# A change to a kernel

A Trainium2 kernel in Tile. Each change is traced through the code before it is run; then its result is given, and at the end why.

## The inputs

The reference program's inputs, by name, type and shape:

~~~text
L0_attn_x: float32 [16, 512, 128]
L0_attn_Wq: float32 [128, 128]
L0_attn_bq: float32 [128]
L0_attn_Wk: float32 [128, 128]
L0_attn_bk: float32 [128]
L0_attn_Wv: float32 [128, 128]
L0_attn_bv: float32 [128]
L0_attn_Wo: float32 [128, 128]
L0_attn_bo: float32 [128]
L0_ffn_gate_w: float32 [8, 128]
L0_ffn_w1: float32 [8, 512, 128]
L0_ffn_w2: float32 [8, 128, 512]
L0_ffn_w3: float32 [8, 512, 128]
~~~

## The kernel

This version passes the check below. Lines that stand in the diff are not repeated here, as marked.

~~~python
import math
from contextlib import ExitStack
import concourse.bass as bass
import concourse.tile as tile
from concourse import mybir
from concourse._compat import with_exitstack
from concourse.masks import make_identity
F32 = mybir.dt.float32
F32R = mybir.dt.float32r
BF16 = mybir.dt.bfloat16
AF = mybir.ActivationFunctionType
ALU = mybir.AluOpType
AX = mybir.AxisListType
P = 128
NHEADS = 16
DK = 8
NG = 4
# ... lines 18 to 25 stand in the diff
DEN_MIN = 1e-9
JITTER2 = 0.02
@with_exitstack
def post_ln_layer(
    ctx: ExitStack,
    tc: tile.TileContext,
    x: bass.AP,
    wqT: bass.AP,
    bq: bass.AP,
    wkT: bass.AP,
    bk: bass.AP,
    wvT: bass.AP,
    bv: bass.AP,
    woT: bass.AP,
    bo: bass.AP,
    gateT: bass.AP,
    w1T: bass.AP,
    w2T: bass.AP,
    w3T: bass.AP,
    out: bass.AP,
):
    nc = tc.nc
    B, L, D = x.shape
    E, F = w1T.shape[1], w1T.shape[2]
    NT = L // P
    NFC = F // P
    SCALE = 1.0 / math.sqrt(DK)
    assert D == P and L == 512 and NT == 4
    const = ctx.enter_context(tc.tile_pool(name="const", bufs=1))
    work = ctx.enter_context(tc.tile_pool(name="work", bufs=2))
    small = ctx.enter_context(tc.tile_pool(name="small", bufs=2))
# ... lines 57 to 70 stand in the diff
    def load_x(b):
        xt = work.tile([P, NT, D], F32, tag="xt", name=f"xt{b}", bufs=3)
        nc.sync.dma_start(xt, x[b].rearrange("(p t) d -> p t d", t=NT))
        xts[b] = xt
    load_x(0)
    dense = const.tile([P, 4, D], F32, name="dense")
    for i, w in enumerate((wqT, wkT, wvT, woT)):
        nc.sync.dma_start(dense[:, i, :], w)
    gate = const.tile([P, E], F32, name="gate")
    nc.sync.dma_start(gate, gateT)
    bvb = const.tile([P, D], F32, name="bvb")
    nc.sync.dma_start(bvb, bv.partition_broadcast(P))
    bob = const.tile([P, D], F32, name="bob")
    nc.sync.dma_start(bob, bo.partition_broadcast(P))
    bqk = const.tile([P, 2], F32, name="bqk")
    for i, bias in enumerate((bq, bk)):
        nc.sync.dma_start(bqk[:, i : i + 1], bias.rearrange("(d o) -> d o", o=1))
    NOPS = 3
    qts, kts, mts = [], [], []
    for i in range(NOPS):
        qts.append(const.tile([P, 2, L], F32R, name=f"qt{i}"))
        kts.append(const.tile([P, 2, L], F32R, name=f"kt{i}"))
        mts.append(const.tile([P, 2, L], BF16, name=f"mt{i}"))
    ones_b = const.tile([P, P], BF16, name="ones_b")
    nc.gpsimd.memset(ones_b, 1.0)
    ident_b = const.tile([P, P], BF16, name="ident_b")
    nc.vector.tensor_copy(ident_b, ident)
    keymask = const.tile([P, 1], F32, name="keymask")
    nc.vector.memset(keymask, 1.0)
    nc.vector.memset(keymask[0:1, :], 0.0)
    vaugs = []
    for i in range(2):
        va = const.tile([P, NT, NHEADS, HV], F32, name=f"vaug{i}")
        nc.gpsimd.memset(va, 0.0)
        nc.gpsimd.memset(va[:, :, :, 16:18], 2.0)
        nc.vector.tensor_scalar(
            va[:, 0, :, 17:18], va[:, 0, :, 17:18], keymask, None, ALU.mult
        )
        vaugs.append(va)
    revidx = const.tile([P, E], F32, name="revidx")
    for e in range(E):
        nc.vector.memset(revidx[:, e : e + 1], float(E - e))
    mhalf = const.tile([P, NT], F32, name="mhalf")
    nc.vector.memset(mhalf, -0.5)
    WROW = 2 * F + NFC * D
    wcat = dram.tile([E * P, WROW], F32, name="wcat")
    def concat_weights():
        rows = wcat.rearrange("(e p) c -> p e c", p=P)
# ... lines 119 to 128 stand in the diff
        before, before, pattern=[[1, P]], compare_op=ALU.is_gt, fill=0.0, base=0,
        channel_multiplier=-1,
    )
    zeros = const.tile([P, 512], F32, name="zeros")
    nc.gpsimd.memset(zeros, 0.0)
    ones = const.tile([P, P], F32, name="ones")
    nc.gpsimd.memset(ones, 1.0)
    ones8 = const.tile([P, E], F32, name="ones8")
    nc.vector.memset(ones8, 1.0)
    zero8 = const.tile([P, E], F32, name="zero8")
# ... lines 139 to 145 stand in the diff
    pidx_i = const.tile([P, 1], mybir.dt.int32, name="pidx_i")
    nc.gpsimd.iota(pidx_i, pattern=[[0, 1]], base=0, channel_multiplier=1)
    pidx = const.tile([P, 1], F32, name="pidx")
# ... lines 149 to 155 stand in the diff
        for t in range(NT):
            nc.vector.bn_stats(st[:, t, :], z[:, t, :])
            if t % 2 == 1:
                yield None
        for t in range(NT):
            nc.vector.bn_aggr(mv[:, t, :], st[:, t, :])
        rs = small.tile([P, NT], F32, tag="lnrs", name=f"lnrs{tag}")
        nc.vector.tensor_scalar_add(rs, mv[:, :, 1], LN_EPS)
        nc.gpsimd.tensor_tensor(rs, rs, mhalf, ALU.pow)
        yield None
        yield None
        off = small.tile([P, NT], F32, tag="lnoff", name=f"lnoff{tag}")
        nc.vector.scalar_tensor_tensor(off, mv[:, :, 0], -1.0, rs, ALU.mult, ALU.mult)
        for t in range(NT):
            nc.scalar.activation(
                dst[:, t, :], z[:, t, :], AF.Identity, bias=off[:, t : t + 1],
# ... lines 172 to 182 stand in the diff
        xTs[b] = xT
        qkrows[b] = [
            dram.tile([NHEADS, HR, L], F32, tag=f"{n}row", name=f"{n}row{b}") for n in "qk"
# ... lines 186 to 193 stand in the diff
            nc.vector.scalar_tensor_tensor(
                lo, qk, bqk[:, i : i + 1], hi.bitcast(F32), ALU.add, ALU.subtract
            )
            for r, src in enumerate(((hi, lo, lo, hi), (hi, lo, hi, lo))[i]):
                nc.sync.dma_start(rows[:, DK * r : DK * r + DK, :], src.bitcast(F32))
    def values(b):
        yield ONE
        xt, xT = xts.pop(b), xTs.pop(b)
        xb = work.tile([P, NT, D], F32, tag="xb", name=f"xb{b}", bufs=3)
        nc.gpsimd.tensor_tensor(
# ... lines 204 to 215 stand in the diff
            bvb.rearrange("p (h d) -> p h d", d=DK).unsqueeze(1).to_broadcast([P, NT, NHEADS, DK]),
            ALU.add,
        )
        nc.gpsimd.tensor_copy(va[:, 1:NT, :, DK : 2 * DK], va[:, 1:NT, :, 0:DK])
        nc.vector.tensor_scalar(
            va[:, 0, :, DK : 2 * DK], va[:, 0, :, 0:DK], keymask, None, ALU.mult
        )
        xbs[b], vas[b] = xb, va
    def operands(b, half):
        return tuple(o[(2 * b + half) % NOPS] for o in (qts, kts, mts))
    def load_operands(b, half):
        for o, rows in zip(operands(b, half), qkrows[b]):
            nc.sync.dma_start(
                o.bitcast(F32),
                rows[8 * half : 8 * half + 8, :, :].rearrange("(s j) r l -> (j r) s l", j=4),
            )
    def maxima(b, n):
        half, s, t, m = n // 16, n // 8 % 2, n // 2 % 4, 1 - n % 2
# ... lines 234 to 248 stand in the diff
        pc = small.tile([P, NT, 4, NPC, 2], BF16, tag="pc", name=f"pc{b}_{half}")
        for r in range(NPC):
            nc.vector.tensor_copy(pc[:, :, :, r, :], nm)
            if r < NPC - 1:
                rest = small.tile([P, NT, 4, 2], F32, tag="rest", name=f"rest{b}_{half}_{r}")
                nc.vector.tensor_tensor(rest, nm, pc[:, :, :, r, :], ALU.subtract)
# ... lines 255 to 263 stand in the diff
        mT = work.tile([n, L], BF16, tag="mT", name=f"mT{b}_{half}", bufs=1)
        nc.scalar.copy(mT, pm[0:n, 0:L])
        mt = operands(b, half)[2]
        for j in range(4):
# ... lines 268 to 278 stand in the diff
                if first:
                    nc.tensor.matmul(
                        pc[:, u, :], ones_b[at : at + NPC, :], mt[at : at + NPC, g % 2, :],
                        start=True, stop=False,
                    )
                else:
                    nc.tensor.matmul(
                        pc[:, u, :], kt[at : at + HR, g % 2, c * P : (c + 1) * P],
                        qt[at : at + HR, g % 2, :], start=False, stop=True,
# ... lines 288 to 308 stand in the diff
            oTs[b, g] = oT
    def after_attention(b, grp):
        at = work.tile([P, NT, D], F32, tag="at", name=f"at{b}", bufs=1)
# ... lines 312 to 318 stand in the diff
        n = NT * NHEADS
        heads = aw.rearrange("p t h r -> p (t h) r")
        nc.vector.scalar_tensor_tensor(
            heads[:, :, 17], heads[:, :, 16], DEN_MIN, heads[:, :, 17], ALU.mult, ALU.max
        )
        den = small.tile([P, n, 2], F32, tag="den", name=f"den{b}")
        nc.vector.reciprocal(den, heads[:, :, 16:18])
        yield None
        both = work.tile([P, n, 2, DK], F32, tag="both", name=f"both{b}", bufs=1)
        nc.vector.tensor_tensor(
            both,
            heads[:, :, 0:16].rearrange("p h (s d) -> p h s d", d=DK),
            den.unsqueeze(3).to_broadcast([P, n, 2, DK]),
            ALU.mult,
        )
        nc.gpsimd.tensor_tensor(
            at.rearrange("p t (h d) -> p (t h) d", d=DK), both[:, :, 0, :], both[:, :, 1, :], ALU.add
# ... lines 336 to 352 stand in the diff
        )
# ... lines 354 to 376 stand in the diff
            self.oh = group.tile([P, SPG, 2 * NT, E], F32, tag="oh", name=f"oh{g}")
            self.count = zero8
    xgs = []
    for i in range(2):
        xgs.append(dram.tile([E * CAP, D], F32, name=f"xg{i}", bufs=1))
    CLEARS = 8
    def clear(i, part):
        rows = E * CAP // CLEARS
        wide = rows * D // P
        nc.sync.dma_start(
            xgs[i][part * rows : (part + 1) * rows, :]
            .rearrange("(p r) d -> p (r d)", p=P).rearrange("p (n c) -> p n c", c=512),
# ... lines 389 to 402 stand in the diff
        oh = grp.oh[:, i, :, :].rearrange("p (s t) e -> p s t e", s=2)
        ix = small.tile([P, 2, NT], F32, tag="ix", name=f"ix{b}")
        wide = [P, NT, E]
        for s in range(2):
            yield None
            if s == 1:
                nc.vector.scalar_tensor_tensor(
                    lg[:, 1, :, :], oh[:, 0, :, :], -BIG, lg[:, 0, :, :], ALU.mult, ALU.add
                )
            nc.vector.tensor_reduce(mx[:, s, :], lg[:, s, :, :], AX.X, ALU.max)
            eq = small.tile(wide, F32, tag="eq", name=f"eq{b}_{s}")
            nc.vector.tensor_tensor(
                eq, lg[:, s, :, :], mx[:, s, :].unsqueeze(2).to_broadcast(wide), ALU.is_equal
            )
            nc.vector.tensor_tensor(eq, eq, revidx.unsqueeze(1).to_broadcast(wide), ALU.mult)
            nc.vector.tensor_reduce(ix[:, s, :], eq, AX.X, ALU.max)
            nc.vector.tensor_tensor(
                oh[:, s, :, :], eq, ix[:, s, :].unsqueeze(2).to_broadcast(wide), ALU.is_equal
            )
        yield None
        ab = small.tile(wide, F32, tag="ab", name=f"ab{b}")
        nc.vector.scalar_tensor_tensor(
            ab, lg[:, 0, :, :], -1.0, lg[:, 0, :, :], ALU.mult, ALU.max
        )
        fac = small.tile([P, 2, NT, E], F32, tag="fac", name=f"fac{b}")
        for s in range(2):
            nc.vector.tensor_tensor(
                fac[:, s, :, :], ab, mx[:, s, :].unsqueeze(2).to_broadcast(wide), ALU.max
            )
        yield None
        dif = small.tile([P, 2 * NT, E], F32, tag="dif", name=f"dif{b}")
        nc.vector.tensor_tensor(
            dif,
            mx.rearrange("p s t -> p (s t)").unsqueeze(2).to_broadcast([P, 2 * NT, E]),
            lg.rearrange("p s t e -> p (s t) e"),
            ALU.subtract,
        )
        keep = small.tile([P, 2 * NT, E], F32, tag="keep", name=f"keep{b}")
        nc.vector.scalar_tensor_tensor(
            keep, fac.rearrange("p s t e -> p (s t) e"), JITTER2, dif, ALU.mult, ALU.is_ge
        )
        ez = small.tile([P, 2 * NT, E], F32, tag="ez", name=f"ez{b}")
        nc.scalar.activation(ez, dif, AF.Exp, scale=-1.0)
        yield None
        nc.vector.tensor_tensor(ez, ez, keep, ALU.mult)
        sm = small.tile([P, 2 * NT], F32, tag="sm", name=f"sm{b}")
        nc.vector.tensor_reduce(sm, ez, AX.X, ALU.add)
        nc.vector.reciprocal(sm, sm)
        nc.vector.scalar_tensor_tensor(
            ez, oh.rearrange("p s t e -> p (s t) e"), 0.5,
            sm.unsqueeze(2).to_broadcast([P, 2 * NT, E]), ALU.mult, ALU.mult,
        )
        nc.vector.tensor_reduce(
            grp.wts[:, i, :, :], ez.rearrange("p (s t) e -> p s t e", s=2), AX.X, ALU.add
        )
        sel = small.tile(wide, F32, tag="sel", name=f"sel{b}")
        nc.vector.tensor_tensor(sel, oh[:, 0, :, :], oh[:, 1, :, :], ALU.add)
# ... lines 460 to 468 stand in the diff
        rank = small.tile([P, NT + 1, E], F32, tag="rank", name=f"rank{b}")
        nc.vector.tensor_copy(rank[:, 0, :], grp.count)
        for t in range(NT):
            nc.vector.tensor_tensor(
                rank[:, t + 1, :], rank[:, t, :], pre[:, 1, t, :], ALU.add
            )
        grp.count = rank[:, NT, :]
        full = small.tile(wide, F32, tag="full", name=f"full{b}")
        nc.vector.tensor_tensor(
            full, rank[:, 0:NT, :], pre[:, 0, :, :], ALU.add
        )
        yield None
        own = small.tile([P, 2, NT, E], F32, tag="own", name=f"own{b}")
        for s in range(2):
# ... lines 483 to 489 stand in the diff
            for s in range(2):
# ... lines 491 to 506 stand in the diff
        end = small.tile([P, E], F32, tag="pl_end", name=f"pl_end{g}")
        nc.vector.tensor_tensor_scan(end, ones8, num, 0.0, ALU.mult, ALU.add)
# ... lines 509 to 636 stand in the diff
            for s in range(2):
# ... lines 638 to 644 stand in the diff
        xr = work.tile([P, NT, D], F32, tag="xr", name=f"xr{b}", bufs=1)
        nc.sync.dma_start(xr.rearrange("p t d -> p (t d)"), grp.x1[i])
        z = work.tile([P, NT, D], F32, tag="z", name=f"z2_{b}")
        for t in range(NT):
            w = grp.wts[:, i, :, t : t + 1]
            nc.vector.scalar_tensor_tensor(
                z[:, t, :], yt[:, 0, t, :], w[:, 0, :], xr[:, t, :], ALU.mult, ALU.add
            )
            nc.vector.scalar_tensor_tensor(
                z[:, t, :], yt[:, 1, t, :], w[:, 1, :], z[:, t, :], ALU.mult, ALU.add
            )
            if t % 2 == 1:
                yield None
        y = work.tile([P, NT, D], F32, tag="y", name=f"y{b}", bufs=1)
        yield from layernorm(y, z, f"f{b}")
        nc.sync.dma_start(out[b].rearrange("(p t) d -> p t d", t=NT), y)
# ... lines 661 to 667 stand in the diff
            self.gen = gen
# ... lines 669 to 674 stand in the diff
    def call(f, *args):
        yield None
        f(*args)
    for b in range(B):
        at = UNITS * b
        if b > 0:
            start(at - UNITS + 5, call(load_operands, b, 0))
            start(at - UNITS + 20, call(load_operands, b, 1))
            start(at - UNITS + 3, values(b))
        if b > 1:
            start(at - 2 * UNITS + 8, call(load_x, b))
            start(at - 2 * UNITS + 22, project(b))
    start(-LEAD + 1, call(load_x, 1))
    start(-LEAD + 4, project(1))
    start(-LEAD + 8, values(0))
    for part in range(CLEARS):
        start(-8 + 5 * part, call(clear, 0, part))
        start(2 * UNITS + 8 * part, call(clear, 1, part))
# ... lines 693 to 711 stand in the diff
            if ahead:
                pm = maxima(*divmod(turn + LEAD, UNITS))
            if now:
                exponentials(b, n, next(unit))
            if ahead:
                reduce_maxima(*pm)
                if (turn + LEAD) % 16 == 15:
                    gen = put_maxima((turn + LEAD) // UNITS, (turn + LEAD) % UNITS // 16)
                    active.insert(0, Steps(gen))
            while late:
# ... lines 722 to 732 stand in the diff
                    last_final = turn
# ... lines 734 to 746 stand in the diff
                        continue
# ... lines 748 to 761 stand in the diff
    ):
        everything()
def kernel(**inputs):
    import numpy as np
    import concourse.bacc as bacc
    from concourse.bass_utils import run_bass_kernel_spmd
    def lay(a, *perm):
        a = np.asarray(a)
        return np.ascontiguousarray(a.transpose(perm) if perm else a)
    g = {k: np.asarray(v) for k, v in inputs.items()}
    E, F, D = g["L0_ffn_w1"].shape
    laid = {
        "x": lay(g["L0_attn_x"]),
        "wqT": lay(g["L0_attn_Wq"], 1, 0), "bq": lay(g["L0_attn_bq"]),
        "wkT": lay(g["L0_attn_Wk"], 1, 0), "bk": lay(g["L0_attn_bk"]),
        "wvT": lay(g["L0_attn_Wv"], 1, 0), "bv": lay(g["L0_attn_bv"]),
        "woT": lay(g["L0_attn_Wo"], 1, 0), "bo": lay(g["L0_attn_bo"]),
        "gateT": lay(g["L0_ffn_gate_w"], 1, 0),
        "w1T": lay(g["L0_ffn_w1"], 2, 0, 1),
        "w2T": lay(g["L0_ffn_w2"].reshape(E, D, F // P, P), 3, 0, 2, 1),
        "w3T": lay(g["L0_ffn_w3"], 2, 0, 1),
    }
    nc = bacc.Bacc("TRN2", target_bir_lowering=False, num_devices=1)
    arrays, args = {}, []
    for name, a in laid.items():
        arrays[f"in_{name}"] = a
        args.append(
            nc.dram_tensor(f"in_{name}", a.shape, mybir.dt.from_np(a.dtype), kind="ExternalInput").ap()
        )
    args.append(nc.dram_tensor("out_0", laid["x"].shape, F32, kind="ExternalOutput").ap())
    with tile.TileContext(nc) as tc:
        post_ln_layer(tc, *args)
    r = run_bass_kernel_spmd(nc, [arrays], core_ids=[0])
    return r.results[0]["out_0"]
~~~

## The check

Each version is built for the chip and then run in the instruction-level simulator with its race detector on. The run must end, and the outputs must be finite and agree with the reference within bounds. A version can fail by a data race, a semaphore race, a deadlock, NaN or inf, wrong values, a read of memory that it has not written, or a refusal by the build. The simulator fills memory that was never written with NaN and refuses most reads of bytes that still belong to an earlier tile. Tile gives a tile its slot at its first write; tiles of one tag take their slots in the order in which the code first writes them, while other ready work may be reordered; a deadlock over slots is found when the kernel is built.

## Change 1, to the kernel above

~~~diff
--- before.py
+++ after.py
@@ -18,8 +18,8 @@
 HR = 32
 NPC = 3
 HV = 32
-SPG = 4
-NTOK = 256
+GROUPS = (3, 4, 4, 3, 2)
+SPG = max(GROUPS)
 BIG = 3.0e38
 LEAD = 20
 LN_EPS = 1e-5
@@ -57,14 +57,41 @@
     ps = ctx.enter_context(tc.tile_pool(name="ps", bufs=1, space=bass.MemoryType.PSUM))
     group = ctx.enter_context(tc.tile_pool(name="group", bufs=3))
     dram = ctx.enter_context(tc.tile_pool(name="dram", bufs=2, space=bass.MemoryType.DRAM))
-    homes = {"psc": ["psc"], "pmx": ["pmx", "psc"], "ph": ["ph"], "av": ["av"], "one": ["one"]}
-    def psum(kind, name, dtype=F32):
-        home = homes[kind]
-        home.append(home.pop(0))
-        shape = [P, 512] if kind in ("av", "one") else [P, 2, 512]
-        if dtype == BF16:
-            shape[-1] *= 2
-        return ps.tile(shape, dtype, tag=home[-1], name=name)
+    banks = ps.tile([P, 8, 512], F32, name="banks")
+    AV = 7
+    freed = {k: 0 for k in range(AV)}
+    held = []
+    dealt = [0]
+    def age(*ks):
+        return min(dealt[0] - freed[k] if k in freed else -1 for k in ks)
+    def take(k):
+        del freed[k]
+        return k
+    def release(*ks):
+        for k in ks:
+            assert k not in freed
+            freed[k] = dealt[0]
+    def pair_free():
+        return any(age(k, k + 1) >= 0 for k in (0, 2, 4))
+    def take_pair():
+        k = max((0, 2, 4), key=lambda k: age(k, k + 1))
+        assert age(k, k + 1) >= 0
+        return take(k), take(k + 1)
+    def pair(ks):
+        return banks[:, ks[0] : ks[1] + 1, :]
+    def one(dtype=F32):
+        def worth(k):
+            return age(k, k ^ 1) - 800 if k < 6 else min(age(k), 800)
+        k = max(sorted(freed), key=worth)
+        held.append(take(k))
+        bank = banks[:, k, :]
+        return bank if dtype == F32 else bank.bitcast(dtype)
+    def mm(out, lhsT, rhs, start=True, stop=True):
+        nc.tensor.matmul(out, lhsT, rhs, start=start, stop=stop)
+        dealt[0] += 2 * rhs.shape[-1]
+    def turned(out, src, identity):
+        nc.tensor.transpose(out, src, identity)
+        dealt[0] += P
     ident = const.tile([P, P], F32, name="ident")
     make_identity(nc, ident)
     xts = {}
@@ -119,10 +146,11 @@
         nc.sync.dma_start(rows[:, :, 0:F], w1T)
         nc.sync.dma_start(rows[:, :, F : 2 * F], w3T)
         nc.sync.dma_start(rows[:, :, 2 * F : WROW], w2T.rearrange("p e c d -> p e (c d)"))
+    def tiles_of(cap):
+        return 2 * cap // P + E - 1
     CAP = SPG * L
-    JT = CAP // NTOK
-    KT = 2 * CAP // NTOK + E - 1
-    SUB = NTOK // P
+    JT = CAP // P
+    KT = tiles_of(CAP)
     before = const.tile([P, P], F32, name="before")
     nc.gpsimd.memset(before, 1.0)
     nc.gpsimd.affine_select(
@@ -139,7 +167,7 @@
     nc.vector.memset(zero8, 0.0)
     edge = const.tile([P, JT], F32, name="edge")
     for j in range(JT):
-        nc.vector.memset(edge[:, j : j + 1], float(j * NTOK))
+        nc.vector.memset(edge[:, j : j + 1], float(j * P))
     kidx = const.tile([P, KT], F32, name="kidx")
     for k in range(KT):
         nc.vector.memset(kidx[:, k : k + 1], float(k))
@@ -149,7 +177,7 @@
     nc.vector.tensor_copy(pidx, pidx_i)
     def transposed(dst, src_tiles):
         for t, s in enumerate(src_tiles):
-            nc.tensor.transpose(dst[:, t * P : (t + 1) * P], s, ident)
+            turned(dst[:, t * P : (t + 1) * P], s, ident)
     def layernorm(dst, z, tag):
         st = small.tile([P, NT, 6], F32, tag="lnst", name=f"lnst{tag}")
         mv = small.tile([P, NT, 2], F32, tag="lnmv", name=f"lnmv{tag}")
@@ -172,11 +200,14 @@
                 scale=rs[:, t : t + 1],
             )
     ONE = "one"
+    PAIR = "pair"
+    TURN = "turn"
+    SCORE = 680
     qkrows, xTs, vas, xbs, nms, oTs = {}, {}, {}, {}, {}, {}
     def project(b):
         xt = xts[b]
         yield ONE
-        pt = psum("one", f"pxT{b}")
+        pt = one()
         transposed(pt, [xt[:, t, :] for t in range(NT)])
         xT = work.tile([P, L], F32, tag="xT", name=f"xT{b}", bufs=3)
         nc.scalar.copy(xT, pt)
@@ -186,8 +217,8 @@
         ]
         for i, rows in enumerate(qkrows[b]):
             yield ONE
-            qk = psum("one", f"pqk{b}_{i}")
-            nc.tensor.matmul(qk, dense[:, i, :], xT, start=True, stop=True)
+            qk = one()
+            mm(qk, dense[:, i, :], xT)
             hi = work.tile([P, L], F32R, tag=f"hi{i}", name=f"hi{i}_{b}", bufs=1)
             nc.scalar.activation(hi, qk, AF.Identity, bias=bqk[:, i : i + 1])
             lo = work.tile([P, L], F32R, tag=f"lo{i}", name=f"lo{i}_{b}", bufs=1)
@@ -204,12 +235,9 @@
             xb, xt, bob.unsqueeze(1).to_broadcast([P, NT, D]), ALU.add
         )
         va = vaugs[b % 2]
-        pv = psum("one", f"pv{b}")
-        for t in range(NT):
-            nc.tensor.matmul(
-                pv[:, t * D : (t + 1) * D], xT[:, t * P : (t + 1) * P], dense[:, 2, :],
-                start=True, stop=True,
-            )
+        pv = one()
+        for t in range(NT):
+            mm(pv[:, t * D : (t + 1) * D], xT[:, t * P : (t + 1) * P], dense[:, 2, :])
         nc.vector.tensor_tensor(
             va[:, :, :, 0:DK],
             pv.rearrange("p (t h d) -> p t h d", t=NT, d=DK),
@@ -234,15 +262,18 @@
         qt, kt, _ = operands(b, half)
         if n % 16 == 0:
             nms[b, half] = small.tile([P, NT, 2, 4], F32, tag="nm", name=f"nm{b}_{half}")
-        pm = psum("pmx", f"pmx{b}_{n}")
+        ks = take_pair()
+        pm = pair(ks)
         for u in range(2):
             at = slice(HR * (2 * m + u), HR * (2 * m + u + 1))
             nc.tensor.matmul(
                 pm[:, u, :], qt[at, s, t * P : (t + 1) * P], kt[at, s, :], start=True, stop=True
             )
-        return pm, nms[b, half][:, t, s, 2 * m : 2 * m + 2]
-    def reduce_maxima(pm, nm):
-        nc.vector.tensor_reduce(nm, pm, AX.X, ALU.max, negate=True)
+        dealt[0] += SCORE // 2
+        return ks, nms[b, half][:, t, s, 2 * m : 2 * m + 2]
+    def reduce_maxima(ks, nm):
+        nc.vector.tensor_reduce(nm, pair(ks), AX.X, ALU.max, negate=True)
+        release(*ks)
     def put_maxima(b, half):
         yield None
         nm = nms.pop((b, half)).rearrange("p t s j -> p t j s")
@@ -255,9 +286,9 @@
                 nm = rest
         yield ONE
         n = 8 * NPC
-        pm = psum("one", f"pnm{b}_{half}", BF16)
-        for t in range(NT):
-            nc.tensor.transpose(
+        pm = one(BF16)
+        for t in range(NT):
+            turned(
                 pm[0:n, t * P : (t + 1) * P],
                 pc[:, t, :, :, :].rearrange("p j r s -> p (j r s)"), ident_b,
             )
@@ -268,11 +299,12 @@
             nc.sync.dma_start(
                 mt[HR * j : HR * j + NPC, :, :], mT[2 * NPC * j : 2 * NPC * (j + 1), :]
             )
-    exs, avs = {}, {}
+    exs = {}
     def scores(b, n):
         g, c, m = n // 8, n // 2 % 4, n % 2
         qt, kt, mt = operands(b, g // 2)
-        pc = psum("psc", f"psc{b}_{n}")
+        ks = take_pair()
+        pc = pair(ks)
         for first in (True, False):
             for u in range(2):
                 at = HR * (2 * m + u)
@@ -288,21 +320,22 @@
                     )
             if first:
                 yield
-        yield pc
-    def exponentials(b, n, pc):
+        dealt[0] += SCORE // 2
+        yield ks
+    def exponentials(b, n, ks):
         ex = work.tile([P, 2, L], F32, tag="ex", name=f"ex{b}_{n}", bufs=4)
-        nc.scalar.activation(ex, pc, AF.Exp, scale=SCALE)
+        nc.scalar.activation(ex, pair(ks), AF.Exp, scale=SCALE)
+        release(*ks)
         exs[b, n] = ex
     def weighted(b, n):
         g, c = n // 8, n // 2 % 4
-        if c == 0:
-            avs[b] = psum("av", f"av{b}_{g}")
-        av, ex = avs[b], (exs.pop((b, n)), exs.pop((b, n + 1)))
+        av, ex = banks[:, AV, :], (exs.pop((b, n)), exs.pop((b, n + 1)))
         for j in range(4):
             nc.tensor.matmul(
                 av[32 * j : 32 * j + 32, :], vas[b][:, c, 4 * g + j, :], ex[j // 2][:, j % 2, :],
                 start=(c == 0), stop=(c == NT - 1),
             )
+        dealt[0] += 2 * L
         if c == NT - 1:
             oT = work.tile([P, L], F32, tag="oT", name=f"oT{b}_{g}", bufs=5)
             nc.scalar.copy(oT, av)
@@ -312,7 +345,7 @@
         aw = work.tile([P, NT, NHEADS, HV], F32, tag="aw", name=f"aw{b}", bufs=1)
         for t in range(NT):
             yield ONE
-            po = psum("one", f"po{b}_{t}")
+            po = one()
             transposed(po, [oTs[b, g][:, t * P : (t + 1) * P] for g in range(NG)])
             nc.scalar.copy(aw[:, t, :, :], po.rearrange("p (h r) -> p h r", r=HV))
         yield None
@@ -336,17 +369,14 @@
         )
         yield None
         yield ONE
-        pa = psum("one", f"pat{b}")
+        pa = one()
         transposed(pa, [at[:, t, :] for t in range(NT)])
         aT = work.tile([P, L], F32, tag="aT", name=f"aT{b}", bufs=1)
         nc.scalar.copy(aT, pa)
         yield ONE
-        pa = psum("one", f"pa{b}")
-        for t in range(NT):
-            nc.tensor.matmul(
-                pa[:, t * D : (t + 1) * D], aT[:, t * P : (t + 1) * P], dense[:, 3, :],
-                start=True, stop=True,
-            )
+        pa = one()
+        for t in range(NT):
+            mm(pa[:, t * D : (t + 1) * D], aT[:, t * P : (t + 1) * P], dense[:, 3, :])
         z = work.tile([P, NT, D], F32, tag="z", name=f"z{b}")
         nc.vector.tensor_tensor(
             z, pa.rearrange("p (t d) -> p t d", d=D), xbs.pop(b), ALU.add
@@ -354,23 +384,25 @@
         yield None
         x1 = work.tile([P, NT, D], F32, tag="x1", name=f"x1_{b}")
         yield from layernorm(x1, z, f"a{b}")
-        nc.sync.dma_start(grp.x1[b % SPG], x1.rearrange("p t d -> p (t d)"))
+        nc.sync.dma_start(grp.x1[b - grp.first], x1.rearrange("p t d -> p (t d)"))
         yield ONE
-        px = psum("one", f"px1{b}")
+        px = one()
         transposed(px, [x1[:, t, :] for t in range(NT)])
         x1T = work.tile([P, L], F32, tag="x1T", name=f"x1T{b}", bufs=1)
         nc.scalar.copy(x1T, px)
         yield from route(b, x1, x1T, grp)
-        if b % SPG == SPG - 1:
+        if b == grp.first + grp.size - 1:
             yield None
             plan(grp)
             ready.append(grp)
     class Group:
         def __init__(self, g):
-            self.g = g
+            self.g, self.size, self.first = g, GROUPS[g], sum(GROUPS[:g])
+            self.cap = self.size * L
+            self.tiles = tiles_of(self.cap)
             self.puts = f"puts{g}"
-            self.xg = xgs[g % 2]
-            self.yg = dram.tile([KT * NTOK, D], F32, tag="yg", name=f"yg{g}")
+            self.xg = xgs[g % 2][0 : E * self.cap, :]
+            self.yg = dram.tile([KT * P, D], F32, tag="yg", name=f"yg{g}")[0 : self.tiles * P, :]
             self.x1 = dram.tile([SPG, P, NT * D], F32, tag="x1d", name=f"x1d{g}", bufs=3)
             self.wts = group.tile([P, SPG, 2, NT], F32, tag="wts", name=f"wts{g}")
             self.rank = group.tile([P, SPG, 2, NT], F32, tag="rk", name=f"rk{g}")
@@ -389,14 +421,11 @@
             zeros.unsqueeze(1).to_broadcast([P, wide // 512, 512]),
         )
     def route(b, x1, x1T, grp):
-        i = b % SPG
+        i = b - grp.first
         yield ONE
-        pg = psum("one", f"pg{b}")
-        for t in range(NT):
-            nc.tensor.matmul(
-                pg[:, t * E : (t + 1) * E], x1T[:, t * P : (t + 1) * P], gate,
-                start=True, stop=True,
-            )
+        pg = one()
+        for t in range(NT):
+            mm(pg[:, t * E : (t + 1) * E], x1T[:, t * P : (t + 1) * P], gate)
         lg = small.tile([P, 2, NT, E], F32, tag="lg", name=f"lg{b}")
         nc.scalar.copy(lg[:, 0, :, :], pg[:, 0 : NT * E].rearrange("p (t e) -> p t e", e=E))
         mx = small.tile([P, 2, NT], F32, tag="mx", name=f"mx{b}")
@@ -460,9 +489,9 @@
         yield ONE
         flat = sel.rearrange("p t e -> p (t e)")
         n = NT * E
-        pk = psum("one", f"prk{b}")
-        nc.tensor.matmul(pk[:, 0:n], before, flat, start=True, stop=True)
-        nc.tensor.matmul(pk[:, n : 2 * n], ones, flat, start=True, stop=True)
+        pk = one()
+        mm(pk[:, 0:n], before, flat)
+        mm(pk[:, n : 2 * n], ones, flat)
         pre = small.tile([P, 2, NT, E], F32, tag="pre", name=f"pre{b}")
         nc.scalar.copy(pre, pk[:, 0 : 2 * n].rearrange("p (s t e) -> p s t e", s=2, e=E))
         yield None
@@ -483,7 +512,9 @@
             nc.vector.tensor_tensor(own[:, s, :, :], oh[:, s, :, :], full, ALU.mult)
         nc.vector.tensor_reduce(grp.rank[:, i, :, :], own, AX.X, ALU.add)
         slot = small.tile([P, 2, NT], F32, tag="slot", name=f"slot{b}")
-        nc.vector.tensor_scalar(slot, ix, -float(CAP), float(E * CAP), ALU.mult, ALU.add)
+        nc.vector.tensor_scalar(
+            slot, ix, -float(grp.cap), float(E * grp.cap), ALU.mult, ALU.add
+        )
         sloti = small.tile([P, 2, NT], mybir.dt.int32, tag="sloti", name=f"sloti{b}")
         nc.vector.tensor_tensor(sloti, slot, grp.rank[:, i, :, :], ALU.add)
         for t in range(NT):
@@ -491,16 +522,17 @@
                 put = nc.gpsimd.indirect_dma_start(
                     out=grp.xg, out_offset=bass.IndirectOffsetOnAxis(ap=sloti[:, s, t : t + 1], axis=0),
                     in_=x1[:, t, :], in_offset=None,
-                    bounds_check=E * CAP - 1, oob_is_err=True,
+                    bounds_check=E * grp.cap - 1, oob_is_err=True,
                 )
                 tc.declare_no_dep(put.ins, group=grp.puts, reason="rows of different tokens")
                 tc.add_to_no_dep_group(grp.puts, put.ins)
     def plan(grp):
         g, I32 = grp.g, mybir.dt.int32
+        JT, KT = grp.cap // P, grp.tiles
         full = small.tile([P, E, JT], F32, tag="pl_full", name=f"pl_full{g}")
         nc.vector.tensor_tensor(
             full, grp.count.unsqueeze(2).to_broadcast([P, E, JT]),
-            edge.unsqueeze(1).to_broadcast([P, E, JT]), ALU.is_gt,
+            edge[:, 0:JT].unsqueeze(1).to_broadcast([P, E, JT]), ALU.is_gt,
         )
         num = small.tile([P, E], F32, tag="pl_num", name=f"pl_num{g}")
         nc.vector.tensor_reduce(num, full, AX.X, ALU.add)
@@ -509,128 +541,114 @@
         past = small.tile([P, KT, E], F32, tag="pl_past", name=f"pl_past{g}")
         wide = [P, KT, E]
         nc.vector.tensor_tensor(
-            past, kidx.unsqueeze(2).to_broadcast(wide), end.unsqueeze(1).to_broadcast(wide), ALU.is_ge
+            past, kidx[:, 0:KT].unsqueeze(2).to_broadcast(wide), end.unsqueeze(1).to_broadcast(wide), ALU.is_ge
         )
         ek = small.tile([P, KT], F32, tag="pl_ek", name=f"pl_ek{g}")
         nc.vector.tensor_reduce(ek, past, AX.X, ALU.add)
         nc.vector.tensor_tensor(past, past, num.unsqueeze(1).to_broadcast(wide), ALU.mult)
         jk = small.tile([P, KT], F32, tag="pl_jk", name=f"pl_jk{g}")
         nc.vector.tensor_reduce(jk, past, AX.X, ALU.add)
-        nc.vector.tensor_tensor(jk, kidx, jk, ALU.subtract)
+        nc.vector.tensor_tensor(jk, kidx[:, 0:KT], jk, ALU.subtract)
         nc.vector.tensor_scalar_min(ek, ek, float(E - 1))
         nc.vector.tensor_scalar_min(jk, jk, float(JT - 1))
         grp.wrow = group.tile([P, KT], I32, tag="wrow", name=f"wrow{g}")
         nc.vector.tensor_scalar(grp.wrow, ek, float(P), pidx, ALU.mult, ALU.add)
         nc.vector.tensor_scalar(jk, jk, float(P), pidx, ALU.mult, ALU.add)
         grp.xrow = group.tile([P, KT], I32, tag="xrow", name=f"xrow{g}")
-        nc.vector.scalar_tensor_tensor(grp.xrow, ek, float(CAP // SUB), jk, ALU.mult, ALU.add)
+        nc.vector.scalar_tensor_tensor(grp.xrow, ek, float(grp.cap), jk, ALU.mult, ALU.add)
         first = small.tile([P, E], F32, tag="pl_first", name=f"pl_first{g}")
         nc.vector.tensor_tensor(first, end, num, ALU.subtract)
-        nc.vector.tensor_scalar_mul(first, first, float(NTOK))
-        n = SPG * 2 * NT
+        nc.vector.tensor_scalar_mul(first, first, float(P))
+        n = grp.size * 2 * NT
         base = small.tile([P, n, E], F32, tag="pl_base", name=f"pl_base{g}")
         nc.vector.tensor_tensor(
-            base, grp.oh.rearrange("p i q e -> p (i q) e"),
+            base, grp.oh[:, 0 : grp.size, :, :].rearrange("p i q e -> p (i q) e"),
             first.unsqueeze(1).to_broadcast([P, n, E]), ALU.mult,
         )
         back = small.tile([P, n], F32, tag="pl_back", name=f"pl_back{g}")
         nc.vector.tensor_reduce(back, base, AX.X, ALU.add)
         grp.yrow = group.tile([P, SPG, 2, NT], I32, tag="yrow", name=f"yrow{g}")
         nc.vector.tensor_tensor(
-            grp.yrow.rearrange("p i s t -> p (i s t)"), back,
-            grp.rank.rearrange("p i s t -> p (i s t)"), ALU.add,
+            grp.yrow[:, 0 : grp.size, :, :].rearrange("p i s t -> p (i s t)"), back,
+            grp.rank[:, 0 : grp.size, :, :].rearrange("p i s t -> p (i s t)"), ALU.add,
         )
     def fetch(grp, k):
         g = grp.g
-        ws = work.tile([P, WROW], F32, tag="ws", name=f"ws{g}_{k}", bufs=4)
+        ws = work.tile([P, WROW], F32, tag="ws", name=f"ws{g}_{k}", bufs=5)
         nc.gpsimd.indirect_dma_start(
             out=ws, out_offset=None, in_=wcat,
             in_offset=bass.IndirectOffsetOnAxis(ap=grp.wrow[:, k : k + 1], axis=0),
             bounds_check=E * P - 1, oob_is_err=True,
         )
-        xs = work.tile([P, NTOK], F32, tag="xs", name=f"xs{g}_{k}", bufs=4)
+        xs = work.tile([P, D], F32, tag="xs", name=f"xs{g}_{k}", bufs=4)
         nc.gpsimd.indirect_dma_start(
-            out=xs, out_offset=None, in_=grp.xg.rearrange("(r i) d -> r (i d)", i=SUB),
+            out=xs, out_offset=None, in_=grp.xg,
             in_offset=bass.IndirectOffsetOnAxis(ap=grp.xrow[:, k : k + 1], axis=0),
-            bounds_check=E * CAP // SUB - 1, oob_is_err=True,
+            bounds_check=E * grp.cap - 1, oob_is_err=True,
         )
         return ws, xs
     def experts(grp):
-        g = grp.g
-        got, xsTs, hTs, fTs = {}, {}, {}, {}
-        def up(k, fp):
-            ws = got[k][0]
-            ph = psum("ph", f"ph{g}_{k}_{fp}")
-            for s in range(2):
-                for i in range(2):
-                    f = s * F + (2 * fp + i) * P
-                    nc.tensor.matmul(
-                        ph[:, s, i * NTOK : (i + 1) * NTOK], ws[:, f : f + P], xsTs[k],
-                        start=True, stop=True,
+        g, KT = grp.g, grp.tiles
+        got, xsTs, hTs = {}, {}, {}
+        def up(k, s, ks):
+            for c in range(NFC):
+                if c == NFC // 2:
+                    yield None
+                f = s * F + c * P
+                mm(banks[:, ks[s], c * P : (c + 1) * P], got[k][0][:, f : f + P], xsTs[k])
+        def activate(k, ks):
+            th = work.tile([P, 512], F32, tag="th", name=f"th{g}_{k}", bufs=2)
+            nc.scalar.activation(th, banks[:, ks[0], :], AF.Tanh, scale=0.5)
+            hTs[k] = work.tile([P, 512], F32, tag="hT", name=f"hT{g}_{k}", bufs=4)
+            def rest():
+                nc.vector.scalar_tensor_tensor(th, th, 1.0, banks[:, ks[0], :], ALU.add, ALU.mult)
+                nc.vector.tensor_tensor(hTs[k], th, banks[:, ks[1], :], ALU.mult)
+                release(*ks)
+            return rest
+        def down_and_turn(j, k):
+            pt = one()
+            yx = work.tile([P, 2, D], F32, tag="yx", name=f"yx{g}_{k}", bufs=3)
+            lo, hi = 0 if j >= 0 else 1, 2 if k < KT else 1
+            if k < KT:
+                turned(pt[:, D : 2 * D], got[k][1], ident)
+                xsTs[k] = yx[:, 1, :]
+            if j >= 0:
+                ws, hT = got.pop(j)[0], hTs.pop(j)
+                for c in range(NFC):
+                    mm(
+                        pt[:, 0:D], hT[:, c * P : (c + 1) * P],
+                        ws[:, 2 * F + c * D : 2 * F + (c + 1) * D],
+                        start=(c == 0), stop=(c == NFC - 1),
                     )
-            th = work.tile([P, 512], F32, tag="th", name=f"th{g}_{k}_{fp}", bufs=2)
-            nc.scalar.activation(th, ph[:, 0, :], AF.Tanh, scale=0.5)
-            hT = work.tile([P, 512], F32, tag="hT", name=f"hT{g}_{k}_{fp}", bufs=4)
-            hTs[k, fp] = hT
-            def rest():
-                nc.vector.scalar_tensor_tensor(th, th, 1.0, ph[:, 0, :], ALU.add, ALU.mult)
-                nc.vector.tensor_tensor(hT, th, ph[:, 1, :], ALU.mult)
-            late.append(rest)
-        def down_and_turn(j, k):
-            pt = psum("one", f"pd{g}_{j}_{k}")
-            if k < KT:
-                xs = got[k][1]
-                transposed(pt[:, NTOK:], [xs[:, i * D : (i + 1) * D] for i in range(SUB)])
+            nc.scalar.copy(
+                yx[:, lo:hi, :], pt[:, lo * D : hi * D].rearrange("p (s d) -> p s d", d=D)
+            )
             if j >= 0:
-                ws = got.pop(j)[0]
-                for f in range(NFC):
-                    nc.tensor.matmul(
-                        pt[:, 0:NTOK], ws[:, 2 * F + f * D : 2 * F + (f + 1) * D],
-                        hTs[j, f // 2][:, f % 2 * NTOK : (f % 2 + 1) * NTOK],
-                        start=(f == 0), stop=(f == NFC - 1),
-                    )
-                fTs[j] = work.tile([P, NTOK], F32, tag="fT", name=f"fT{g}_{j}")
-                nc.scalar.copy(fTs[j], pt[:, 0:NTOK])
-            if k < KT:
-                xsTs[k] = work.tile([P, NTOK], F32, tag="xsT", name=f"xsT{g}_{k}")
-                nc.scalar.copy(xsTs[k], pt[:, NTOK:])
-        def give(k):
-            pf = psum("one", f"pf{g}_{k}")
-            fT = fTs.pop(k)
-            transposed(pf, [fT[:, i * P : (i + 1) * P] for i in range(SUB)])
-            ys = work.tile([P, NTOK], F32, tag="ys", name=f"ys{g}_{k}")
-            nc.scalar.copy(ys, pf[:, 0:NTOK])
-            nc.sync.dma_start(
-                grp.yg[k * NTOK : (k + 1) * NTOK, :].rearrange("(p i) d -> p (i d)", i=SUB), ys
-            )
-        AHEAD = 2
+                nc.sync.dma_start(grp.yg[j * P : (j + 1) * P, :], yx[:, 0, :])
         for k in range(AHEAD):
             got[k] = fetch(grp, k)
         for _ in range(WAIT):
-            yield None
+            yield TURN
         yield ONE
         down_and_turn(-1, 0)
-        for k in range(KT):
-            yield None
-            up(k, 0)
-            yield ONE
-            down_and_turn(k - 1, k + 1)
-            if k + AHEAD < KT:
-                got[k + AHEAD] = fetch(grp, k + AHEAD)
-            yield None
-            up(k, 1)
-            if k > 0:
+        for k in range(KT + 2):
+            if k < KT:
+                yield PAIR
+                ks = take_pair()
+                yield from up(k, 0, ks)
+                rest = activate(k, ks)
+            if k > 1 or k + 1 < KT:
                 yield ONE
-                give(k - 1)
-        yield None
-        yield ONE
-        down_and_turn(KT - 1, KT)
-        yield None
-        yield ONE
-        give(KT - 1)
+                down_and_turn(k - 2, k + 1)
+            if k < KT:
+                yield None
+                yield from up(k, 1, ks)
+                late.append(rest)
+                if k + AHEAD < KT:
+                    got[k + AHEAD] = fetch(grp, k + AHEAD)
         finished.append(grp)
     def finish(grp, i):
-        b = grp.g * SPG + i
+        b = grp.first + i
         yield None
         yt = work.tile([P, 2, NT, D], F32, tag="yt", name=f"yt{b}", bufs=1)
         for t in range(NT):
@@ -638,7 +656,7 @@
                 nc.gpsimd.indirect_dma_start(
                     out=yt[:, s, t, :], out_offset=None, in_=grp.yg,
                     in_offset=bass.IndirectOffsetOnAxis(ap=grp.yrow[:, i, s, t : t + 1], axis=0),
-                    bounds_check=KT * NTOK - 1, oob_is_err=True,
+                    bounds_check=grp.tiles * P - 1, oob_is_err=True,
                 )
         for _ in range(4):
             yield None
@@ -661,7 +679,10 @@
     ready, finished, finishing, late = [], [], [], []
     UNITS = 32
     WAIT = 8
-    steps = WAIT + 4 * KT + 4
+    AHEAD = 3
+    CHAIN = 28
+    BASE = 1450
+    TILE = 12 * 2 * P + P
     grps, active, begun, finals, running = {}, [], {}, [], []
     class Steps:
         def __init__(self, gen):
@@ -669,6 +690,8 @@
             self.more()
         def more(self):
             self.need = next(self.gen, "end")
+            while held:
+                release(held.pop())
             return self.need != "end"
     def start(turn, gen):
         begun.setdefault(turn, []).append(gen)
@@ -693,19 +716,19 @@
     start(UNITS + 16, call(concat_weights))
     def everything():
         for gen in (project(0),):
-            for _ in gen:
+            gen = Steps(gen)
+            while gen.more():
                 pass
         for half in range(2):
             load_operands(0, half)
-        turn, due, last_final = -LEAD, 0.0, -UNITS
-        while turn < UNITS * B + 2 or active or running or finishing or ready:
+        turn, last_final = -LEAD, -UNITS
+        end = UNITS * B
+        while turn < end + 2 or active or running or finishing or ready or late:
             b, n = divmod(turn, UNITS)
-            now, ahead = 0 <= turn < UNITS * B, turn + LEAD < UNITS * B
-            if turn == 0:
-                homes["pmx"].remove("psc")
-            if turn == UNITS * B + 2:
-                homes["ph"] += ["psc", "pmx"]
-                homes["one"] += ["av"]
+            now, ahead = 0 <= turn < end, turn + LEAD < end
+            if turn == end + 2:
+                release(AV)
+            before_turn = dealt[0]
             if now:
                 unit = scores(b, n)
                 next(unit)
@@ -722,11 +745,11 @@
                 late.pop(0)()
             active.extend(Steps(gen) for gen in begun.pop(turn, []))
             if n == 2 and 0 < b <= B:
-                g = (b - 1) // SPG
-                if (b - 1) % SPG == 0:
+                g = next(g for g in range(len(GROUPS)) if b <= sum(GROUPS[: g + 1]))
+                if g not in grps:
                     grps[g] = Group(g)
                 active.append(Steps(after_attention(b - 1, grps[g])))
-            if finishing and (turn - last_final >= UNITS - 4 or turn >= UNITS * B):
+            if finishing and (turn - last_final >= UNITS - 10 or turn >= end):
                 if not any(gen in active for gen in finals):
                     finals.append(Steps(finishing.pop(0)))
                     active.append(finals[-1])
@@ -734,13 +757,10 @@
             if not running and ready:
                 grp = ready.pop(0)
                 running.append(Steps(experts(grp)))
-                span = UNITS * SPG + (16 if grp.g == B // SPG - 2 else -2)
-                due = 0.0
-            tile_step = False
-            if running:
-                due += 1.0 if turn >= UNITS * B else steps / span
-                tile_step = due >= 1.0
-            taken = tile_step and running[0].need == ONE
+                last = grp.first + grp.size + (GROUPS[grp.g + 1] if grp.g + 1 < len(GROUPS) else 0)
+                until = UNITS * last + CHAIN
+                left = grp.tiles * TILE
+            taken = False
             for gen in list(active):
                 if gen.need == ONE:
                     if taken:
@@ -748,14 +768,28 @@
                     taken = True
                 if not gen.more():
                     active.remove(gen)
-            if n % 2 == 1 and 1 < turn <= UNITS * B + 1:
+            if n % 2 == 1 and 1 < turn <= end + 1:
                 weighted(*divmod(turn - 3, UNITS))
-            if tile_step:
-                due -= 1.0
-                if not running[0].more():
-                    running.pop()
-                    grp = finished.pop()
-                    finishing.extend(finish(grp, i) for i in range(SPG))
+            if running:
+                goal = BASE + left / max(until - turn, 1) if turn < end else 2 * TILE
+                first = True
+                while running and (first or dealt[0] - before_turn < goal):
+                    gen, at = running[0], dealt[0]
+                    if gen.need == PAIR and (late if turn < end + 2 else not pair_free()):
+                        break
+                    if gen.need == TURN and not first:
+                        break
+                    if dealt[0] - before_turn >= goal and gen.need != TURN:
+                        break
+                    first = False
+                    if not gen.more():
+                        running.pop()
+                        grp = finished.pop()
+                        finishing.extend(finish(grp, i) for i in range(grp.size))
+                    left -= dealt[0] - at
+                    if turn >= end + 2:
+                        while late:
+                            late.pop(0)()
             turn += 1
     with tc.manual_schedule(
         engines={mybir.EngineType.PE, mybir.EngineType.DVE, mybir.EngineType.Activation}
~~~

### Trace

1. The hunks in order:
 - Constants: `SPG = 4` and `NTOK = 256` become `GROUPS = (3, 4, 4, 3, 2)` and `SPG = 4`.
 - PSUM: tagged tiles become one `banks` tile of 8 banks, with a Python book (`freed`, `held`, `dealt`).
 - `CAP`, `JT`, `KT`, `edge`, `kidx`: 128-token tiles.
 - `transposed`: `turned`; `project`, `values`, `put_maxima`, `after_attention`, `route`: `one()`.
 - `maxima`, `scores`, `exponentials`: pairs. `weighted`: bank 7.
 - `Group`, `route`, `plan`: per-group `cap` and `tiles`; slices of `xg`, `yg`, `edge`, `kidx`, `oh`, `rank`.
 - `fetch`: `ws` bufs 5, `xs` [P, D]. `experts` is rewritten with `yx` bufs 3.
 - Scheduler: `left`, `until`, `goal`; finals every 22 turns.

2. PSUM space. `banks` is [P, 8, 512] F32, 16 KiB per partition, exactly the eight 2 KiB banks. Every matmul output stays in one bank.

3. Can `one()` be handed out again before its consumer is issued? `Steps.more` releases `held` after each `next`. `project` copies `pt` before its next yield, and both `hi` and `lo` read `qk` before theirs. `values`, `put_maxima`, the four `po`, both `pa`, `px`, `pg` and `pk` all evacuate in the same step. `down_and_turn` copies before returning. Later writers follow in program order, so Tile orders the bank reuse.

4. Can `take_pair` fail its assertion? At the top of a turn `scores` takes one pair and `maxima` one. `experts` holds at most one, because `gen.need == PAIR and (late ...)` breaks until the preceding `rest` has released. That makes three pairs, with bank 6 left. `one()` runs after the releases in `exponentials` and `reduce_maxima`. After `end + 2`, `pair_free()` guards the take and `late` is drained after each step. Bank 7 is freed at `end + 2`, after the last `weighted` at `end + 1` has issued its `oT` copy.

5. Written bits. The Trainium skill's PSUM page says that `first_mm` clears bits over the bank and the written quadrants. In `down_and_turn` the transpose into `pt[:, D:2D]` comes before the group in `pt[:, 0:D]`, and nothing else enters the bank between c = 0 and 3. `up` uses single matmuls with start and stop. The two u halves of `scores` lie in different banks. The four `weighted` outputs lie in four quadrants. No group loses its bits.

6. Expert algebra. The old `hTs[j, f // 2]` with two chunks per half fixes NFC = 4, F = 512. `up` gives [f, token] in `c * P` columns. `down` uses `hT` [f, token] as lhsT and the `w2T` chunk [f, d] as rhs, giving [token, d]. `yx[:, 0, :]` then goes to `yg[j*P:(j+1)*P]`, row for row. `yrow` = first × 128 + rank addresses the same rows.

7. Indices. `xrow` is at most (E−1)·cap + (JT−1)·128 + 127 = E·cap − 1, the bound given. Slots run e·cap + rank. Size 3 gives cap 1536 and, with E = 8, 31 tiles; size 4 gives 39; size 2 gives 23. The sum of ceilings stays within 2·cap/128 + E − 1. `clear` fills all E·CAP rows, so tail tiles and padding read finite data. Clears of `xgs[1]` end near turn 120, and its first puts come after turn 130.

8. Buffers in `experts`. At k = 0, `down_and_turn(-2, 1)` copies only half 1, with tiles 0 to 2 fetched. At a middle k, `ws` k−2 is popped before k+3 is fetched: five live, bufs 5. `yx` k+1 replaces k−2, whose `up` is issued. At the end k = KT+1 does down(KT−1). Every j from 0 to KT−1 is covered.

9. SBUF, with E = 8, padded to 32 bytes. `const` is 54784. `work` is 137216, of which `ws` 30720, `ex` 16384 and `oT` 10240. `small` is 2 × 7104 = 14208, and `group` is 3 × 1728 = 5184. The total is 211392 bytes against 208 KiB = 212992, so it fits by 1600.

10. Group lifetimes. `until` is 252, 380 and 476 for groups 0 to 2. Finals of group 1 start near 380, 402, 424 and 446, before group 4 (first b = 14, attention tail from 482) claims its `wts` slot. `xgs[0]` gets puts of group 2 from about turn 280, after experts of group 0 end.

11. Is `rest(k)` always issued before `down` reads `hT` k? For k < KT−1 the next PAIR demands an empty `late`. The tail has no PAIR: after `late.append(rest)` for KT−1 come down(KT−2) and down(KT−1), each behind `yield ONE` only. If both ran in the turn of the append, before `end + 2`, `hT` would be read before it is written.

12. Numbers for that. `left` is 2560 before the appending step (512), then 1024 and 1024. The last down joins the turn only if `left` − 1024 is below the turn's budget. An even turn spends 680 outside, so its budget is 770 + left/T. An odd turn spends 1704, so it has left/T − 254. With T = `until - turn` = 4 and `left` 2560 the even budget is 1410, below 1536: safe. At T = 2, `left` of 2560 or 3072 would fault; at T = 1, so would 2560 or more.

13. Is that state reached? The outside load averages 680 + 512 + about 278 = 1470, against BASE 1450. Each turn also overshoots `goal` by part of a step (512 to 1152), less what PAIR breaks waste, so `left` falls faster than the line to `until`. In group 2, ρ = left/T starts near 1400 while a tile tends to take two turns, 1600 per turn. ρ sinks towards 1000 by T = 14 and below 770 by T = 6, so `left` at T = 2 should be under 2560. Groups 0 and 1 start slower. Group 3 still has about 40000 left at turn 512, and group 4 runs wholly under the draining branch. This is an estimate, not a proof.

14. Operands. Each DVE instruction in `rest` has one PSUM input. `bank.bitcast(BF16)` gives 1024 columns, as the old shape did. The indirect DMAs take DRAM slices at offset 0.

15. Weighing. No certain fault was found. The riskiest new access is the read of `hT` KT−1 in the last down. It is kept behind `rest` by the `goal` test `dealt[0] - before_turn >= goal`, and only by pacing. Next is the SBUF margin of 1600 bytes. A pass is forecast; were it to fail, the unwritten `hT` read would come first.

Verdict before the run: it passes the check (chance of passing: 69 in 100).

### Result

The version passed the check.

## Why change 1 passed

A near version was refused by the build:

~~~text
ValueError: Not enough space for pool "group" with 5.0625 kb per partition, max_allocated=0 in MemoryType.SB. There was 0.46875 kb per partition left
  Pool allocated at kernel.py:58
  line 827, in kernel: post_ln_layer(tc, *args)
~~~

From that version to this one:

~~~diff
--- before.py
+++ after.py
@@ -403,5 +403,5 @@
             self.puts = f"puts{g}"
             self.xg = xgs[g % 2][0 : E * self.cap, :]
-            self.yg = dram.tile([KT * P, D], F32, tag="yg", name=f"yg{g}")
+            self.yg = dram.tile([KT * P, D], F32, tag="yg", name=f"yg{g}")[0 : self.tiles * P, :]
             self.x1 = dram.tile([SPG, P, NT * D], F32, tag="x1d", name=f"x1d{g}", bufs=3)
             self.wts = group.tile([P, SPG, 2, NT], F32, tag="wts", name=f"wts{g}")
@@ -575,5 +575,5 @@
     def fetch(grp, k):
         g = grp.g
-        ws = work.tile([P, WROW], F32, tag="ws", name=f"ws{g}_{k}", bufs=6)
+        ws = work.tile([P, WROW], F32, tag="ws", name=f"ws{g}_{k}", bufs=5)
         nc.gpsimd.indirect_dma_start(
             out=ws, out_offset=None, in_=wcat,
@@ -657,5 +657,5 @@
                     out=yt[:, s, t, :], out_offset=None, in_=grp.yg,
                     in_offset=bass.IndirectOffsetOnAxis(ap=grp.yrow[:, i, s, t : t + 1], axis=0),
-                    bounds_check=KT * P - 1, oob_is_err=True,
+                    bounds_check=grp.tiles * P - 1, oob_is_err=True,
                 )
         for _ in range(4):
~~~

The tightest place is SBUF. With F = 512, `WROW` is 1536 floats, so one `ws` buffer takes 6144 bytes (6 KiB). The near version kept six. Its message gives 0.46875 KiB left where pool "group" needs 5.0625 KiB, a shortfall of 4704 bytes. `bufs=5` returns 6144 bytes, so the pool fits with 1440 bytes over. The other two differing lines slice a DRAM tile and set a gather bound; neither takes SBUF. The deciding rule, that all SBUF pools open at the same time must fit in a partition, comes from the message.

Five buffers are also enough for the loop. At trip k, `down_and_turn(k - 2, k + 1)` pops weight tile k−2 before `fetch(grp, k + AHEAD)` asks for tile k+3, and tiles k−1 to k+3 make five.

The PSUM book holds because `Steps.more` releases `held` only after the step that copies the bank out, and before `end + 2` a PAIR step breaks while `late` is not empty; from then on `pair_free()` guards it. The last tile has no later PAIR. Its `hT` is safe only if `rest` is issued before the last `down_and_turn`. In groups whose tail runs before `end + 2` that rests on the pacing test against `goal`. From `end + 2` on, `late` is drained after each step.

On a chip. No chip run of this version is shown, and a pass in the simulator leaves that open.

The trace in hindsight. The forecast was right. Steps 8 and 9 decided the SBUF question: five live `ws` tiles, and a sum that fits. Step 9 is false where it says "it fits by 1600": the near message gives 480 + 6144 − 5184 = 1440 bytes. The printed tiles do add up to 211392, so the builder had 160 bytes less than the step's 212992; the printed text does not say where they went. Step 15 repeats it in "SBUF margin of 1600 bytes". The message confirms the 5184 bytes of `group`.

Step 12's numbers recount correctly. Step 13 estimates the pacing and says so; "about 40000 left at turn 512" is not derived there. The pass settles the tail doubt for this schedule and these groups only; other values of `GROUPS`, `BASE` or `CHAIN` are not run.

To carry over. When a change deepens a prefetch, count the tiles live at the moment of the fetch, then add the SBUF pools in bytes with a few hundred bytes in reserve. When a deferred step writes what a later step reads, check the last trip, where the guard of the next trip is absent.
